# Embedding lookup, three pairwise-interaction ReLU layers and a scoring MLP

A Trainium2 kernel in raw Bass, and a series of changes to it. Each change is traced through the code, then its result is given.

The batch of 1024 rows is cut into 8 tiles of 128; for each tile GpSimd gathers 16 embedding rows per batch row, the Tensor engine transposes them into four `x_ps` buffers and Scalar copies them to `xt`. Vector, GpSimd and Scalar form the pairwise products, nine rounds of column-tiled matmuls contract them in `acc`, and biased ReLUs followed by `sum_z0` and `fold_z0` give the first layer's 16 outputs. Layers 1 and 2 multiply the projections in `p_ps` by the previous layer's outputs into `y`, which Scalar, helped by Vector in `finish`, sums into `h` through `accum_out`; `h` then passes through a two-hidden-layer MLP to `score`. The queues interleave stages of up to five tiles: `over_tiles` issues three tiles, a loop over two pairs and the last tile, and `finish` drains the rest. Counting semaphores, with thresholds computed from the tile index, order the five queues.

## The inputs

The reference program's inputs, by name, type and shape:

~~~text
dense_ctx: float32 [1024, 16]
ids: int32 [1024, 16]
tbl_0: float32 [1000, 256]
tbl_1: float32 [1250, 256]
tbl_2: float32 [1250, 256]
tbl_3: float32 [1000, 256]
tbl_4: float32 [1000, 256]
tbl_5: float32 [1000, 256]
tbl_6: float32 [1250, 256]
tbl_7: float32 [12500, 256]
tbl_8: float32 [1000, 256]
tbl_9: float32 [1250, 256]
tbl_10: float32 [12500, 256]
tbl_11: float32 [1250, 256]
tbl_12: float32 [12500, 256]
tbl_13: float32 [12500, 256]
tbl_14: float32 [12500, 256]
tbl_15: float32 [12500, 256]
W_top1: float32 [64, 512]
b_top1: float32 [512]
W_top2: float32 [512, 256]
b_top2: float32 [256]
W_top3: float32 [256, 1]
L0_rec_Ws: float32 [3, 16, 256]
L0_rec_bs: float32 [3, 16]
~~~

## The kernel

This version passes the check below.

~~~python
from contextlib import ExitStack
import concourse.bass as bass
from concourse import mybir
ALU = mybir.AluOpType
ACT = mybir.ActivationFunctionType
F32 = mybir.dt.float32
I32 = mybir.dt.int32
AX_X = mybir.AxisListType.X
P = 128
B = 1024
F = 16
E = 256
HALVES = E // P
FE = HALVES * P
TILES = B // P
STEPS = F // 2
LAYERS = 3
CTX = 16
H_IN = LAYERS * F + CTX
H1 = 512
H2 = 256
MAIN = [4 * j for j in range(STEPS)]
RING = sum(MAIN[:STEPS - 1])
SLOT = [sum(MAIN[:j]) if j < STEPS - 1 else MAIN[1] + MAIN[2] for j in range(STEPS)]
GROUP = 4
GROUP_SLOT = [SLOT[j] + GROUP * i for j in range(STEPS) for i in range(MAIN[j] // GROUP)]
ROUNDS = len(GROUP_SLOT) // 4
ROUND_STEP = [min(j for j in range(STEPS) if sum(MAIN[:j + 1]) >= 4 * GROUP * (r + 1)) for r in range(ROUNDS)]
DIAG_ROUND = ROUNDS - 2
ODD_ROUND = ROUNDS + 1
N_ROUND = ROUNDS + 2
BANKS = 5
BANK_OF_PRODUCTS = [(0, 0), (0, 1), (1, 0), (1, 1), (2, 0), (2, 1), (3, 1)]
BANK_ROUND = [1, 3, 6, 7, ODD_ROUND]
BANK_COLS = [GROUP * P] * 4 + [2 * P]
SUM_SLOTS = sum(BANK_COLS) // P
POOL_G_FIRST = [0] * STEPS
POOL_G = [0, 0, 1, 1, 2, 2, 3, 2]
POOL_G_LAST = [0, 1, 2, 3, 3, 4, 4, 4]
GATHERED_AT = [[], [], [0], [1, 2], [3], [4], [], [5, 6, 7]]
N_DVE = STEPS
N_POOL = sum(g > 0 for g in POOL_G)
XBANKS = 4
ACC_OF_BANK = [0, 1, 1, 0, 1]
ACC_OF_PT = 0
SETUP_STEPS = 10
SHARED = 6
def pool_features(t):
    if isinstance(t, int) and t in (0, TILES - 1):
        return POOL_G_LAST if t else POOL_G_FIRST
    return POOL_G
def pool_count(t, j):
    if isinstance(t, int) and t == 0:
        return 0
    return N_POOL * (t - 1) + sum(g > 0 for g in pool_features(t)[:j + 1])
def place(r):
    return r if r < DIAG_ROUND else r + 1
def rounds_of(slots):
    return [i // 4 for i, first in enumerate(GROUP_SLOT) if any(first <= s < first + GROUP for s in slots)]
def last_round(slots, before=ROUNDS):
    return place(max(r for r in rounds_of(slots) if r < before))
def build(nc, dense_ctx, ids, tables, W_top1, b_top1, W_top2, b_top2, W_top3, Ws, bs, out):
    with ExitStack() as ctx:
        def sb(name, shape, dt=F32):
            return ctx.enter_context(nc.sbuf_tensor(name, shape, dt))
        def ps(name, shape, dt=F32):
            return ctx.enter_context(nc.psum_tensor(name, shape, dt))
        def sem(name):
            return ctx.enter_context(nc.semaphore(name))
        idx = sb("idx", [P, 2, F], I32)
        rows = sb("rows", [P, F, E])
        xt = sb("xt", [P, 2, F, FE])
        prod = sb("prod", [P, RING, FE])
        diag = sb("diag", [P, F, FE])
        odd = sb("odd", [P, STEPS, FE])
        relu0 = sb("relu0", [P, SUM_SLOTS, P])
        pt = sb("pt", [P, GROUP * P])
        y = sb("y", [P, 2, F // 4, F // 2, 4 * F])
        h = sb("h", [P, 2, P])
        ident = sb("ident", [P, P])
        fold = sb("fold", [P, 2 * F])
        z0_part = sb("z0_part", [P, P])
        second = sb("second", [P, 1])
        w_rows = sb("w_rows", [LAYERS * F, E])
        w0 = sb("w0", [P, HALVES, 2, 2 * F])
        w0_half = sb("w0_half", [P, HALVES, 2 * F])
        w12 = sb("w12", [P, HALVES, 2 * F])
        bias_all = sb("bias_all", [P, LAYERS * F])
        bias_masked = sb("bias_masked", [P, F])
        bias0 = sb("bias0", [P, 1])
        bias0_2nd = sb("bias0_2nd", [P, 1])
        bias_bank = sb("bias_bank", [P, 3])
        vec_rows = sb("vec_rows", [8, P])
        vec = sb("vec", [P, 8])
        w1 = sb("w1", [H_IN, H1])
        w2 = sb("w2", [P, H1 // P, H2])
        h_t = sb("h_t", [H_IN, P])
        hid1 = sb("hid1", [P, H1 // P, P])
        hid2 = sb("hid2", [P, H2 // P, P])
        score = sb("score", [1, B])
        x_ps = [ps(f"x_ps{i}", [P, 2, FE]) for i in range(XBANKS)]
        acc = [ps(f"acc{i}", [P, GROUP * P]) for i in range(2)]
        p_ps = ps("p_ps", [P, F // 4, 2, F, 4])
        mlp = ps("mlp", [P, H1])
        late_banks = [bank[:, :, :].rearrange("p f e -> p (f e)") for bank in x_ps[1:4]]
        idx_loaded = [sem(f"idx_loaded{i}") for i in range(2)]
        ctx_loaded = [sem(f"ctx_loaded{i}") for i in range(2)]
        weights_loaded = sem("weights_loaded")
        rows_landed = [sem(f"rows_landed{j}") for j in range(STEPS)]
        zeroed = sem("zeroed")
        ident_ready = sem("ident_ready")
        setup_turned = sem("setup_turned")
        setup_copied = sem("setup_copied")
        setup_step = sem("setup_step")
        turned = sem("turned")
        copied = sem("copied")
        squared = sem("squared")
        dve_mult = sem("dve_mult")
        pool_mult = sem("pool_mult")
        odd_mult = sem("odd_mult")
        rounds_done = sem("rounds_done")
        projected = sem("projected")
        relued = sem("relued")
        pt_copied = sem("pt_copied")
        z0_summed = sem("z0_summed")
        z0_copied = sem("z0_copied")
        z0_folded = sem("z0_folded")
        z0_ready = sem("z0_ready")
        p_ready = sem("p_ready")
        y_ready = sem("y_ready")
        y_summed = sem("y_summed")
        y_shared = sem("y_shared")
        h_turned = sem("h_turned")
        h_copied = sem("h_copied")
        hid1_ready = sem("hid1_ready")
        hid1_relued = sem("hid1_relued")
        hid2_ready = sem("hid2_ready")
        hid2_relued = sem("hid2_relued")
        zero_ready = sem("zero_ready")
        score_ready = sem("score_ready")
        score_copied = sem("score_copied")
        out_written = sem("out_written")
        ids_t = ids.rearrange("(t p) f -> t p f", p=P)
        ctx_t = dense_ctx.rearrange("(t p) c -> t p c", p=P)
        def need(eng, semaphore, value):
            if not isinstance(value, int) or value > 0:
                eng.wait_ge(semaphore, value)
        def over_tiles(eng, tile):
            for t in range(3):
                tile(t, t % 2)
            with eng.Fori(0, (TILES - 4) // 2) as pair:
                tile(2 * pair + 3, 1)
                tile(2 * pair + 4, 0)
            tile(TILES - 1, (TILES - 1) % 2)
        def loads(t, parity):
            return 8 * (t - parity) + 16
        def scaled(t, layer, half, i):
            if is_last(t):
                return 4 * t + 3 * (layer - 1) + (3 if half else 2 if i >= F // 4 else 1)
            return 4 * t + 2 * (layer - 1) + half + 1
        def slots_of(j, features, others):
            return [SLOT[j] + 2 * j * f + g for f in features for g in others]
        def free_slots(eng, t, j, slots):
            if j == STEPS - 1:
                eng.wait_ge(rounds_done, N_ROUND * t + last_round(slots, before=ROUNDS - 2) + 1)
            elif not is_first(t):
                eng.wait_ge(rounds_done, N_ROUND * (t - 1) + last_round(slots) + 1)
        def is_first(t):
            return isinstance(t, int) and t == 0
        def is_last(t):
            return isinstance(t, int) and t == TILES - 1
        def exists(t):
            return not isinstance(t, int) or 0 <= t < TILES
        def mlp_bank(t):
            if isinstance(t, int) and t >= TILES - 3:
                return late_banks[t - (TILES - 3)]
            return mlp
        def tower(t, c):
            if is_last(t):
                return (late_banks[2], late_banks[0], acc[0], acc[1])[c][:, 0:P]
            return mlp_bank(t)[:, c * P:(c + 1) * P]
        def chunks(t, n, c):
            return n * t + (c + 1 if is_last(t) else n)
        block = ctx.enter_context(nc.Block())
        @block.sync
        def _(sp):
            sp.dma_start(idx[:, 0, :], ids_t[0]).then_inc(idx_loaded[0], 16)
            sp.dma_start(idx[:, 1, :], ids_t[1]).then_inc(idx_loaded[1], 16)
            sp.dma_start(w_rows[:, :], Ws.rearrange("l o e -> (l o) e")).then_inc(weights_loaded, 16)
            sp.dma_start(vec_rows[0:4, :], b_top1.rearrange("(c p) -> c p", p=P)).then_inc(weights_loaded, 16)
            sp.dma_start(vec_rows[4:6, :], b_top2.rearrange("(c p) -> c p", p=P)).then_inc(weights_loaded, 16)
            sp.dma_start(vec_rows[6:8, :], W_top3.rearrange("(c p) o -> c (p o)", p=P)).then_inc(weights_loaded, 16)
            sp.dma_start(bias_all[:, :], bs.rearrange("l o -> (l o)").partition_broadcast(P)).then_inc(weights_loaded, 16)
            sp.dma_start(w1[:, :], W_top1).then_inc(weights_loaded, 16)
            sp.dma_start(w2[:, :, :], W_top2.rearrange("(c p) n -> p c n", p=P)).then_inc(weights_loaded, 16)
            sp.dma_start(h[:, 0, LAYERS * F:H_IN], ctx_t[0]).then_inc(ctx_loaded[0], 16)
            sp.dma_start(h[:, 1, LAYERS * F:H_IN], ctx_t[1]).then_inc(ctx_loaded[1], 16)
            def load_idx(t, parity):
                sp.wait_ge(turned, STEPS * (t - 1))
                sp.dma_start(idx[:, parity, :], ids_t[t]).then_inc(idx_loaded[parity], 16)
            def load_ctx(t, parity):
                sp.wait_ge(h_turned, t - 1)
                sp.dma_start(h[:, parity, LAYERS * F:H_IN], ctx_t[t]).then_inc(ctx_loaded[parity], 16)
            load_idx(2, 0)
            load_idx(3, 1)
            with sp.Fori(0, TILES // 2 - 2) as pair:
                for parity in range(2):
                    load_idx(2 * pair + 4 + parity, parity)
                    load_ctx(2 * pair + 2 + parity, parity)
            load_ctx(TILES - 2, 0)
            load_ctx(TILES - 1, 1)
            sp.wait_ge(score_copied, TILES)
            sp.dma_start(out.rearrange("b o -> o b"), score[:, :]).then_inc(out_written, 16)
            sp.wait_ge(out_written, 16)
        @block.gpsimd
        def _(pool):
            pool.memset(ident[:, :], 0.0).then_inc(zeroed, 1)
            pool.wait_ge(zeroed, 1)
            pool.affine_select(out=ident[:, :], in_=ident[:, :], compare_op=ALU.not_equal, fill=1.0,
                               base=0, pattern=[[-1, P]], channel_multiplier=1).then_inc(ident_ready, 1)
            def gather(parity, j):
                for f in (2 * j, 2 * j + 1):
                    pool.indirect_dma_start(
                        out=rows[:, f, :], out_offset=None, in_=tables[f],
                        in_offset=bass.IndirectOffsetOnAxis(ap=idx[:, parity, f:f + 1], axis=0),
                    ).then_inc(rows_landed[j], 16)
            def multiply(t, parity, j):
                pool.wait_ge(copied, STEPS * t + j + 1)
                n = pool_features(t)[j]
                free_slots(pool, t, j, slots_of(j, (0, 1), range(n)))
                new_x = xt[:, parity, 2 * j:2 * j + 2, :]
                old_x = xt[:, parity, 0:n, :]
                out_ = prod[:, SLOT[j]:SLOT[j] + MAIN[j], :].rearrange("p (f g) e -> p f g e", f=2)[:, :, 0:n, :]
                if n == 1:
                    pool.tensor_tensor(out_[:, :, 0, :], old_x.to_broadcast([P, 2, FE]), new_x,
                                       ALU.mult).then_inc(pool_mult, 1)
                else:
                    pool.tensor_tensor(out_, old_x.unsqueeze(1).to_broadcast([P, 2, n, FE]),
                                       new_x.unsqueeze(2).to_broadcast([P, 2, n, FE]),
                                       ALU.mult).then_inc(pool_mult, 1)
            def multiply_odd(t, parity):
                pool.wait_ge(copied, STEPS * t + STEPS)
                need(pool, rounds_done, N_ROUND * t)
                by_pair = xt[:, parity, :, :].rearrange("p (j two) e -> p j two e", two=2)
                pool.tensor_tensor(odd[:, :, :], by_pair[:, :, 0, :], by_pair[:, :, 1, :],
                                   ALU.mult).then_inc(odd_mult, 1)
            def tile(t, parity):
                for j in range(STEPS):
                    if j == 2 and exists(t + 1):
                        pool.wait_ge(idx_loaded[1 - parity], loads(t + 1, 1 - parity))
                    if pool_features(t)[j]:
                        multiply(t, parity, j)
                    if j == STEPS - 1 and not is_first(t):
                        multiply_odd(t, parity)
                    if exists(t + 1):
                        for g in GATHERED_AT[j]:
                            if is_first(t):
                                pool.wait_ge(turned, g + 1)
                            gather(1 - parity, g)
                if is_first(t):
                    multiply_odd(t, parity)
            pool.wait_ge(idx_loaded[0], 16)
            for j in range(STEPS):
                gather(0, j)
            over_tiles(pool, tile)
        @block.scalar
        def _(act):
            act.wait_ge(setup_step, 2)
            act.wait_ge(setup_turned, 1)
            for half in range(HALVES):
                turned_w = mlp[:, half * 64:half * 64 + LAYERS * F]
                act.copy(w0[:, half, 0, 0:F], turned_w[:, 0:F])
                act.copy(w0[:, half, 1, F:2 * F], turned_w[:, 0:F])
                act.mul(w0_half[:, half, 0:F], turned_w[:, 0:F], 0.5)
                act.copy(w12[:, half, :], turned_w[:, F:3 * F])
            act.copy(vec[:, :], mlp[:, P:P + 8]).then_inc(setup_copied, 1)
            def features(t, parity, j):
                act.wait_ge(turned, STEPS * t + j + 1)
                if j == 0 and exists(t - 2):
                    act.wait_ge(projected, t - 1)
                    act.wait_ge(odd_mult, t - 1)
                act.copy(xt[:, parity, 2 * j:2 * j + 2, :], x_ps[j % XBANKS][:, :, :]).then_inc(copied, 1)
            def squares(t, parity, q):
                if q == 0:
                    need(act, rounds_done, N_ROUND * (t - 1) + DIAG_ROUND + 1 if exists(t - 1) else 0)
                act.wait_ge(copied, STEPS * t + 2 * q + 2)
                act.activation(diag[:, 4 * q:4 * q + 4, :], xt[:, parity, 4 * q:4 * q + 4, :],
                               ACT.Square).then_inc(squared, 1)
            def relu_bank(t, k):
                act.wait_ge(rounds_done, N_ROUND * t + BANK_ROUND[k] + 1)
                if k == 0 and exists(t - 1):
                    act.wait_ge(z0_summed, t)
                n = BANK_COLS[k] // P
                act.activation(relu0[:, GROUP * k:GROUP * k + n, :].rearrange("p n b -> p (n b)"),
                               acc[ACC_OF_BANK[k]][:, 0:BANK_COLS[k]], ACT.Relu,
                               bias=bias_bank[:, max(k - 2, 0):max(k - 2, 0) + 1], scale=2.0).then_inc(relued, 1)
            def copy_pt(t):
                act.wait_ge(projected, t + 1)
                need(act, p_ready, t)
                act.copy(pt[:, :], acc[ACC_OF_PT][:, :]).then_inc(pt_copied, 1)
            def copy_z0_part(t):
                act.wait_ge(z0_summed, t + 1)
                act.copy(z0_part[:, :], mlp[:, 0:P]).then_inc(z0_copied, 1)
            def copy_z0(t, parity):
                act.wait_ge(z0_folded, t + 1)
                act.wait_ge(ctx_loaded[parity], loads(t, parity))
                act.copy(h[:, parity, 0:F], mlp[:, 0:F]).then_inc(z0_ready, 1)
            def sum_layer(t, parity, layer, half, outputs=F // 2):
                for i in range(outputs):
                    if i == 0 or is_last(t) and half == 0 and i == F // 4:
                        act.wait_ge(y_ready, scaled(t, layer, half, i))
                    o = layer * F + half * (F // 2) + i
                    last = act.activation(y[:, half, :, i, :], y[:, half, :, i, :], ACT.Relu,
                                          bias=bias_all[:, o:o + 1], accum_out=h[:, parity, o:o + 1])
                last.then_inc(y_summed, 1)
            def copy_h(t):
                act.wait_ge(h_turned, t + 1)
                act.copy(h_t[:, :], tower(t, 0)[0:H_IN, :]).then_inc(h_copied, 1)
            def relu_hid1(t):
                for c in range(H1 // P):
                    act.wait_ge(hid1_ready, chunks(t, H1 // P, c))
                    act.activation(hid1[:, c, :], tower(t, c), ACT.Relu,
                                   bias=vec[:, c:c + 1]).then_inc(hid1_relued, 1)
            def relu_hid2(t):
                for c in range(H2 // P):
                    act.wait_ge(hid2_ready, chunks(t, H2 // P, c))
                    act.activation(hid2[:, c, :], tower(t, c), ACT.Relu,
                                   bias=vec[:, 4 + c:5 + c]).then_inc(hid2_relued, 1)
            def copy_score(t):
                act.wait_ge(score_ready, t + 1)
                act.copy(score[:, bass.ts(t, P)], tower(t, 2)[0:1, :]).then_inc(score_copied, 1)
            def tile(t, parity):
                one, two, three = exists(t - 1), exists(t - 2), exists(t - 3)
                other = 1 - parity
                features(t, parity, 3)
                features(t, parity, 4)
                if three:
                    copy_h(t - 3)
                if one:
                    relu_bank(t - 1, 2)
                if two:
                    sum_layer(t - 2, parity, 1, 1)
                features(t, parity, 5)
                if three:
                    relu_hid1(t - 3)
                if one:
                    relu_bank(t - 1, 3)
                features(t, parity, 6)
                if one:
                    relu_bank(t - 1, 4)
                features(t, parity, 7)
                if three:
                    relu_hid2(t - 3)
                squares(t, parity, 0)
                if three:
                    copy_score(t - 3)
                if two:
                    sum_layer(t - 2, parity, 2, 0)
                if exists(t + 1):
                    features(t + 1, other, 0)
                squares(t, parity, 1)
                if one:
                    copy_z0_part(t - 1)
                relu_bank(t, 0)
                if two:
                    sum_layer(t - 2, parity, 2, 1)
                if one:
                    copy_z0(t - 1, other)
                if exists(t + 1):
                    features(t + 1, other, 1)
                copy_pt(t)
                squares(t, parity, 2)
                if exists(t + 1):
                    features(t + 1, other, 2)
                relu_bank(t, 1)
                squares(t, parity, 3)
                if one:
                    sum_layer(t - 1, other, 1, 0)
            def finish(t, parity):
                other = 1 - parity
                relu_bank(t, 2)
                sum_layer(t - 1, other, 1, 1, F // 2 - SHARED)
                copy_h(t - 2)
                relu_bank(t, 3)
                relu_bank(t, 4)
                relu_hid1(t - 2)
                sum_layer(t - 1, other, 2, 0)
                sum_layer(t - 1, other, 2, 1, F // 2 - SHARED)
                relu_hid2(t - 2)
                copy_h(t - 1)
                sum_layer(t, parity, 1, 0)
                sum_layer(t, parity, 1, 1, F // 2 - SHARED)
                copy_score(t - 2)
                relu_hid1(t - 1)
                sum_layer(t, parity, 2, 0)
                relu_hid2(t - 1)
                sum_layer(t, parity, 2, 1, F // 2 - SHARED)
                copy_score(t - 1)
                copy_h(t)
                relu_hid1(t)
                relu_hid2(t)
                copy_score(t)
            for j in range(3):
                features(0, 0, j)
            act.wait_ge(setup_step, SETUP_STEPS)
            over_tiles(act, tile)
            finish(TILES - 1, (TILES - 1) % 2)
        @block.vector
        def _(dve):
            dve.memset(w0[:, :, :, :], 0.0).then_inc(setup_step, 1)
            dve.memset(w0_half[:, :, :], 0.0).then_inc(setup_step, 1)
            dve.memset(h[:, :, H_IN:P], 0.0)
            dve.memset(fold[:, F:2 * F], 0.0)
            steps = [2]
            def link(instruction):
                instruction.then_inc(setup_step, 1)
                steps[0] += 1
                dve.wait_ge(setup_step, steps[0])
            dve.wait_ge(ident_ready, 1)
            dve.wait_ge(weights_loaded, 16 * 7)
            link(dve.tensor_reduce(fold[:, 0:F], ident[:, :].rearrange("p (k o) -> p o k", o=F), AX_X, ALU.add))
            link(dve.tensor_reduce(second[:, :], ident[:, :].rearrange("p (k o) -> p k o", o=2 * F)[:, :, F:2 * F],
                                   mybir.AxisListType.XY, ALU.add))
            link(dve.tensor_tensor(bias_masked[:, :], fold[:, 0:F], bias_all[:, 0:F], ALU.mult))
            link(dve.tensor_reduce(bias0[:, :], bias_masked[:, :], AX_X, ALU.add))
            link(dve.tensor_tensor(bias0_2nd[:, :], bias0[:, :], second[:, :], ALU.mult))
            link(dve.tensor_scalar(bias_bank[:, 0:1], bias0[:, :], 2.0, None, ALU.mult))
            link(dve.tensor_tensor(bias_bank[:, 1:2], bias0[:, :], bias0_2nd[:, :], ALU.add))
            link(dve.scalar_tensor_tensor(out=bias_bank[:, 2:3], in0=bias0_2nd[:, :], scalar=-2.0,
                                          in1=bias_bank[:, 0:1], op0=ALU.mult, op1=ALU.add))
            assert steps[0] == SETUP_STEPS
            def multiply(t, parity, j, feature=None):
                dve.wait_ge(copied, STEPS * t + j + 1)
                g0, g1 = pool_features(t)[j], 2 * j
                free_slots(dve, t, j, slots_of(j, (0, 1) if feature is None else (feature,), range(g0, g1)))
                n = g1 - g0
                out_ = prod[:, SLOT[j]:SLOT[j] + MAIN[j], :].rearrange("p (f g) e -> p f g e", f=2)[:, :, g0:g1, :]
                if feature is None:
                    a = xt[:, parity, g0:g1, :].unsqueeze(1).to_broadcast([P, 2, n, FE])
                    b = x_ps[j % XBANKS][:, :, :].unsqueeze(2).to_broadcast([P, 2, n, FE])
                    dve.tensor_tensor(out_, a, b, ALU.mult).then_inc(dve_mult, 1)
                else:
                    b = x_ps[j % XBANKS][:, feature:feature + 1, :].to_broadcast([P, n, FE])
                    dve.tensor_tensor(out_[:, feature, :, :], xt[:, parity, g0:g1, :], b, ALU.mult).then_inc(dve_mult, 1)
            def copy_z0_part(t):
                dve.wait_ge(z0_summed, t + 1)
                dve.tensor_copy(z0_part[:, :], mlp[:, 0:P]).then_inc(z0_copied, 1)
            def copy_z0(t, parity):
                dve.wait_ge(z0_folded, t + 1)
                dve.wait_ge(ctx_loaded[parity], loads(t, parity))
                dve.tensor_copy(h[:, parity, 0:F], mlp[:, 0:F]).then_inc(z0_ready, 1)
            def scale_layer(t, parity, layer, half):
                if layer == 1 and half == 0:
                    dve.wait_ge(z0_ready, t + 1)
                    dve.wait_ge(p_ready, t + 1)
                if layer == 1:
                    need(dve, y_summed, 4 * t - 1 + half if exists(t - 1) else 0)
                    if half == 1 and is_last(t):
                        dve.wait_ge(y_shared, 2)
                if layer == 2 and half == 0:
                    dve.wait_ge(y_summed, 4 * t + 2)
                    if isinstance(t, int) and t >= TILES - 2:
                        dve.wait_ge(y_shared, 2 * (t - (TILES - 2)) + 1)
                n = F // 4 if is_last(t) and half == 0 else F // 2
                for i in range(0, F // 2, n):
                    o = half * (F // 2) + i
                    a = p_ps[:, :, layer - 1, o:o + n, :].rearrange("p c o i -> p c (o i)")
                    b = h[:, parity, (layer - 1) * F:layer * F]
                    dve.tensor_tensor(y[:, half, :, i:i + n, :].rearrange("p c o (i g) -> p c (o i) g", g=F),
                                      a.unsqueeze(3).to_broadcast([P, F // 4, n * 4, F]),
                                      b.unsqueeze(1).unsqueeze(1).to_broadcast([P, F // 4, n * 4, F]),
                                      ALU.mult).then_inc(y_ready, 1)
            def share_layer(t, parity, layer):
                dve.wait_ge(zero_ready, 1)
                dve.wait_ge(y_ready, scaled(t, layer, 1, F // 2))
                for i in range(F // 2 - SHARED, F // 2):
                    o = layer * F + F // 2 + i
                    last = dve.scalar_tensor_tensor(out=y[:, 1, :, i, :], in0=y[:, 1, :, i, :],
                                                    scalar=bias_all[:, o:o + 1],
                                                    in1=zero.unsqueeze(1).to_broadcast([P, F // 4, 4 * F]),
                                                    op0=ALU.add, op1=ALU.max, accum_out=h[:, parity, o:o + 1])
                last.then_inc(y_shared, 1)
            def tile(t, parity):
                one, two = exists(t - 1), exists(t - 2)
                other = 1 - parity
                if two:
                    scale_layer(t - 2, parity, 1, 1)
                multiply(t, parity, 1)
                multiply(t, parity, 2)
                multiply(t, parity, 3)
                if two:
                    scale_layer(t - 2, parity, 2, 0)
                multiply(t, parity, 4)
                if two:
                    scale_layer(t - 2, parity, 2, 1)
                multiply(t, parity, 5)
                multiply(t, parity, 6)
                if is_last(t):
                    multiply(t, parity, 7, 0)
                if one:
                    scale_layer(t - 1, other, 1, 0)
                if not is_last(t):
                    multiply(t, parity, 7, 0)
                multiply(t, parity, 7, 1)
            def finish(t, parity):
                other = 1 - parity
                dve.memset(zero, 0.0).then_inc(zero_ready, 1)
                scale_layer(t - 1, other, 1, 1)
                share_layer(t - 1, other, 1)
                scale_layer(t - 1, other, 2, 0)
                copy_z0_part(t)
                scale_layer(t - 1, other, 2, 1)
                copy_z0(t, parity)
                share_layer(t - 1, other, 2)
                scale_layer(t, parity, 1, 0)
                scale_layer(t, parity, 1, 1)
                share_layer(t, parity, 1)
                scale_layer(t, parity, 2, 0)
                scale_layer(t, parity, 2, 1)
                share_layer(t, parity, 2)
            zero = x_ps[0][:, 0, 0:1]
            over_tiles(dve, tile)
            finish(TILES - 1, (TILES - 1) % 2)
        @block.tensor
        def _(pe):
            pe.wait_ge(weights_loaded, 16 * 7)
            pe.wait_ge(ident_ready, 1)
            for half in range(HALVES):
                pe.transpose(mlp[:, half * 64:half * 64 + LAYERS * F], w_rows[:, half * P:(half + 1) * P],
                             ident[0:LAYERS * F, 0:LAYERS * F])
            pe.transpose(mlp[:, P:P + 8], vec_rows[:, :], ident[0:8, 0:8]).then_inc(setup_turned, 1)
            def turn(t, j):
                pe.wait_ge(rows_landed[j], 32 * t + 32)
                if j >= XBANKS or exists(t - 1):
                    before = t if j >= XBANKS else t - 1
                    jb = (j - XBANKS) % STEPS
                    pe.wait_ge(copied, STEPS * before + jb + 1)
                    if jb > 0:
                        pe.wait_ge(dve_mult, N_DVE * before + (jb if jb < STEPS - 1 else N_DVE))
                for f in range(2):
                    for half in range(HALVES):
                        last = pe.transpose(x_ps[j % XBANKS][:, f, half * P:(half + 1) * P],
                                            rows[:, 2 * j + f, half * P:(half + 1) * P], ident[:, :])
                last.then_inc(turned, 1)
            def bank_free(t, k):
                if k == 0:
                    need(pe, relued, BANKS * (t - 1) + 4 if exists(t - 1) else 0)
                elif k == 1:
                    need(pe, relued, BANKS * t)
                elif k == 2:
                    pe.wait_ge(relued, BANKS * t + 2)
                elif k == 3:
                    pe.wait_ge(pt_copied, t + 1)
                elif k == 4:
                    pe.wait_ge(relued, BANKS * t + 3)
            def contract(t, k, second_half, groups, weights, cols):
                for half in range(HALVES):
                    for c in range(4):
                        last = pe.matmul(acc[ACC_OF_BANK[k]][32 * c:32 * c + 32, 0:cols], weights[:, half, :],
                                         groups[c][:, :, half * P:(half + 1) * P],
                                         start=(not second_half and half == 0),
                                         stop=((second_half or k == BANKS - 1) and half == HALVES - 1),
                                         tile_position=(0, 32 * c))
                last.then_inc(rounds_done, 1)
            def product_round(t, r):
                j = ROUND_STEP[r]
                bank, second_half = BANK_OF_PRODUCTS[r]
                pe.wait_ge(dve_mult, N_DVE * t + (N_DVE if r == ROUNDS - 1 else j))
                need(pe, pool_mult, pool_count(t, j))
                if not second_half:
                    bank_free(t, bank)
                groups = [prod[:, GROUP_SLOT[4 * r + c]:GROUP_SLOT[4 * r + c] + GROUP, :] for c in range(4)]
                contract(t, bank, second_half, groups, w0[:, :, second_half, :], GROUP * P)
            def diag_round(t):
                pe.wait_ge(squared, 4 * t + 4)
                bank_free(t, 3)
                contract(t, 3, 0, [diag[:, 4 * c:4 * c + 4, :] for c in range(4)], w0_half, GROUP * P)
            def odd_round(t):
                pe.wait_ge(odd_mult, t + 1)
                bank_free(t, 4)
                contract(t, 4, 0, [odd[:, 2 * c:2 * c + 2, :] for c in range(4)], w0[:, :, 0, :], 2 * P)
            def project(t, parity):
                pe.wait_ge(copied, STEPS * t + STEPS)
                pe.wait_ge(relued, BANKS * t + 1)
                for half in range(HALVES):
                    for c in range(4):
                        last = pe.matmul(acc[ACC_OF_PT][32 * c:32 * c + 32, :], w12[:, half, :],
                                         xt[:, parity, 4 * c:4 * c + 4, half * P:(half + 1) * P],
                                         start=(half == 0), stop=(half == HALVES - 1), tile_position=(0, 32 * c))
                last.then_inc(projected, 1)
            def turn_pt(t):
                pe.wait_ge(pt_copied, t + 1)
                need(pe, y_ready, 4 * t)
                for i in range(4):
                    last = pe.transpose(p_ps[:, :, :, :, i].rearrange("p c l o -> p (c l o)"),
                                        pt[:, i * P:(i + 1) * P], ident[:, :])
                last.then_inc(p_ready, 1)
            def sum_z0(t):
                pe.wait_ge(relued, BANKS * (t + 1))
                if exists(t - 2):
                    pe.wait_ge(score_copied, t - 2 if is_last(t) else t - 1)
                for n in range(SUM_SLOTS):
                    c = n % 4
                    last = pe.matmul(mlp[32 * c:32 * c + 32, 0:P], fold[:, :], relu0[:, n, :],
                                     start=(n < 4), stop=(n >= SUM_SLOTS - 4), tile_position=(0, 32 * c))
                last.then_inc(z0_summed, 1)
            def fold_z0(t):
                pe.wait_ge(z0_copied, t + 1)
                pe.matmul(mlp[:, 0:F], z0_part[:, :], fold[:, 0:F], start=True, stop=True).then_inc(z0_folded, 1)
            def turn_h(t, parity, newest):
                pe.wait_ge(ctx_loaded[parity], loads(t, parity))
                pe.wait_ge(y_summed, 4 * t + 4)
                if isinstance(t, int) and t >= TILES - 2:
                    pe.wait_ge(y_shared, 2 * (t - (TILES - 2)) + 2)
                if mlp_bank(t) is mlp:
                    pe.wait_ge(z0_ready, newest + 1)
                pe.transpose(tower(t, 0), h[:, parity, :], ident[:, :]).then_inc(h_turned, 1)
            def top1(t):
                pe.wait_ge(h_copied, t + 1)
                for c in range(H1 // P):
                    pe.matmul(tower(t, c), w1[:, c * P:(c + 1) * P], h_t[:, :],
                              start=True, stop=True).then_inc(hid1_ready, 1)
            def top2(t):
                for m in range(H2 // P):
                    for c in range(H1 // P):
                        if m == 0:
                            pe.wait_ge(hid1_relued, chunks(t, H1 // P, c))
                        last = pe.matmul(tower(t, m), w2[:, c, m * P:(m + 1) * P], hid1[:, c, :],
                                         start=(c == 0), stop=(c == H1 // P - 1))
                    last.then_inc(hid2_ready, 1)
            def top3(t):
                for c in range(H2 // P):
                    pe.wait_ge(hid2_relued, chunks(t, H2 // P, c))
                    last = pe.matmul(tower(t, 2)[0:1, :], vec[:, 6 + c:7 + c], hid2[:, c, :],
                                     start=(c == 0), stop=(c == H2 // P - 1))
                last.then_inc(score_ready, 1)
            def tile(t, parity):
                one, two, three = exists(t - 1), exists(t - 2), exists(t - 3)
                turn(t, 3)
                turn(t, 4)
                if one:
                    product_round(t - 1, 6)
                turn(t, 5)
                if three:
                    top1(t - 3)
                turn(t, 6)
                if one:
                    odd_round(t - 1)
                if three:
                    top2(t - 3)
                turn(t, 7)
                product_round(t, 0)
                if three:
                    top3(t - 3)
                if exists(t + 1):
                    turn(t + 1, 0)
                if one:
                    sum_z0(t - 1)
                product_round(t, 1)
                if one:
                    turn_pt(t - 1)
                product_round(t, 2)
                if one:
                    fold_z0(t - 1)
                if exists(t + 1):
                    turn(t + 1, 1)
                project(t, parity)
                if exists(t + 1):
                    turn(t + 1, 2)
                product_round(t, 3)
                product_round(t, 4)
                if two and not is_last(t):
                    turn_h(t - 2, parity, t - 1)
                diag_round(t)
                if not is_last(t):
                    product_round(t, 5)
            def finish(t, parity):
                product_round(t, 5)
                product_round(t, 6)
                turn_h(t - 2, parity, t - 1)
                odd_round(t)
                top1(t - 2)
                sum_z0(t)
                top2(t - 2)
                fold_z0(t)
                turn_pt(t)
                top3(t - 2)
                turn_h(t - 1, 1 - parity, t)
                top1(t - 1)
                top2(t - 1)
                top3(t - 1)
                turn_h(t, parity, t)
                top1(t)
                top2(t)
                top3(t)
            for j in range(3):
                turn(0, j)
            pe.wait_ge(setup_copied, 1)
            pe.wait_ge(setup_step, SETUP_STEPS)
            over_tiles(pe, tile)
            finish(TILES - 1, (TILES - 1) % 2)
_TABLES = [f"tbl_{f}" for f in range(F)]
_INS = ["dense_ctx", "ids", *_TABLES, "W_top1", "b_top1", "W_top2", "b_top2", "W_top3", "L0_rec_Ws", "L0_rec_bs"]
def kernel(**inputs):
    import numpy as np
    import concourse.bacc as bacc
    from concourse.bass_utils import run_bass_kernel_spmd
    nc = bacc.Bacc("TRN2", target_bir_lowering=False, num_devices=1)
    arrays, args = {}, {}
    for name in _INS:
        a = np.ascontiguousarray(inputs[name])
        arrays[f"in_{name}"] = a
        args[name] = nc.dram_tensor(f"in_{name}", a.shape, mybir.dt.from_np(a.dtype), kind="ExternalInput").ap()
    out = nc.dram_tensor("out", (B, 1), F32, kind="ExternalOutput").ap()
    build(nc, args["dense_ctx"], args["ids"], [args[n] for n in _TABLES], args["W_top1"], args["b_top1"],
          args["W_top2"], args["b_top2"], args["W_top3"], args["L0_rec_Ws"], args["L0_rec_bs"], out)
    r = run_bass_kernel_spmd(nc, [arrays], core_ids=[0])
    return r.results[0]["out"]
~~~

## The check

Each version is built for the chip and then run in the instruction-level simulator with its race detector on. The run must end, and the outputs must be finite and agree with the reference within bounds. A version can fail by a data race (a PSUM bank conflict among them), a semaphore race, a deadlock, NaN or inf, wrong values, a read of memory that it has not written, or a refusal by the build. The simulator fills memory that was never written with NaN and refuses most reads of bytes that still belong to an earlier tile.

## Change 1, to the kernel above

This one passes the check and is taken as given; some later changes start from it.

~~~diff
--- before.py
+++ after.py
@@ -76,6 +76,7 @@
         relu0 = sb("relu0", [P, SUM_SLOTS, P])
         pt = sb("pt", [P, GROUP * P])
         y = sb("y", [P, 2, F // 4, F // 2, 4 * F])
+        p_sb = sb("p_sb", [P, F // 4, 2, F, 4])
         h = sb("h", [P, 2, P])
         ident = sb("ident", [P, P])
         fold = sb("fold", [P, 2 * F])
@@ -127,6 +128,8 @@
         z0_folded = sem("z0_folded")
         z0_ready = sem("z0_ready")
         p_ready = sem("p_ready")
+        p_copied = sem("p_copied")
+        y_begun = sem("y_begun")
         y_ready = sem("y_ready")
         y_summed = sem("y_summed")
         y_shared = sem("y_shared")
~~~

## Change 2, on top of change 1

~~~diff
--- before.py
+++ after.py
@@ -45,6 +45,7 @@
 ACC_OF_PT = 0
 SETUP_STEPS = 10
 SHARED = 6
+ACT_G = 6
 def pool_features(t):
     if isinstance(t, int) and t in (0, TILES - 1):
         return POOL_G_LAST if t else POOL_G_FIRST
@@ -268,15 +269,16 @@
             over_tiles(pool, tile)
         @block.scalar
         def _(act):
-            act.wait_ge(setup_step, 2)
-            act.wait_ge(setup_turned, 1)
-            for half in range(HALVES):
-                turned_w = mlp[:, half * 64:half * 64 + LAYERS * F]
-                act.copy(w0[:, half, 0, 0:F], turned_w[:, 0:F])
-                act.copy(w0[:, half, 1, F:2 * F], turned_w[:, 0:F])
-                act.mul(w0_half[:, half, 0:F], turned_w[:, 0:F], 0.5)
-                act.copy(w12[:, half, :], turned_w[:, F:3 * F])
-            act.copy(vec[:, :], mlp[:, P:P + 8]).then_inc(setup_copied, 1)
+            def copy_weights():
+                act.wait_ge(setup_step, 2)
+                act.wait_ge(setup_turned, 1)
+                for half in range(HALVES):
+                    turned_w = mlp[:, half * 64:half * 64 + LAYERS * F]
+                    act.copy(w0[:, half, 0, 0:F], turned_w[:, 0:F])
+                    act.copy(w0[:, half, 1, F:2 * F], turned_w[:, 0:F])
+                    act.mul(w0_half[:, half, 0:F], turned_w[:, 0:F], 0.5)
+                    act.copy(w12[:, half, :], turned_w[:, F:3 * F])
+                act.copy(vec[:, :], mlp[:, P:P + 8]).then_inc(setup_copied, 1)
             def features(t, parity, j):
                 act.wait_ge(turned, STEPS * t + j + 1)
                 if j == 0 and exists(t - 2):
@@ -308,7 +310,25 @@
                 act.wait_ge(z0_folded, t + 1)
                 act.wait_ge(ctx_loaded[parity], loads(t, parity))
                 act.copy(h[:, parity, 0:F], mlp[:, 0:F]).then_inc(z0_ready, 1)
+            def copy_p(t):
+                act.wait_ge(p_ready, t + 1)
+                act.copy(p_sb[:, :, :, :, :], p_ps[:, :, :, :, :]).then_inc(p_copied, 1)
+            def begin_layer(t, parity, layer):
+                if layer == 1:
+                    act.wait_ge(z0_ready, t + 1)
+                    act.wait_ge(p_copied, t + 1)
+                else:
+                    act.wait_ge(y_summed, 4 * t + 2)
+                    if isinstance(t, int) and t >= TILES - 2:
+                        act.wait_ge(y_shared, 2 * (t - (TILES - 2)) + 1)
+                a = p_sb[:, :, layer - 1, :, :].rearrange("p c (h o) i -> p h c (o i)", h=2)
+                by_g = y[:, :, :, :, :].rearrange("p h c o (i g) -> p h c (o i) g", g=F)
+                for g in range(ACT_G):
+                    z_g = h[:, parity, (layer - 1) * F + g:(layer - 1) * F + g + 1]
+                    last = act.mul(by_g[:, :, :, :, g], a, z_g)
+                last.then_inc(y_begun, 1)
             def sum_layer(t, parity, layer, half, outputs=F // 2):
+                act.wait_ge(y_begun, 2 * t + layer)
                 for i in range(outputs):
                     if i == 0 or is_last(t) and half == 0 and i == F // 4:
                         act.wait_ge(y_ready, scaled(t, layer, half, i))
@@ -343,6 +363,7 @@
                     relu_bank(t - 1, 2)
                 if two:
                     sum_layer(t - 2, parity, 1, 1)
+                    begin_layer(t - 2, parity, 2)
                 features(t, parity, 5)
                 if three:
                     relu_hid1(t - 3)
@@ -369,9 +390,12 @@
                     sum_layer(t - 2, parity, 2, 1)
                 if one:
                     copy_z0(t - 1, other)
+                    copy_p(t - 1)
                 if exists(t + 1):
                     features(t + 1, other, 1)
                 copy_pt(t)
+                if one:
+                    begin_layer(t - 1, other, 1)
                 squares(t, parity, 2)
                 if exists(t + 1):
                     features(t + 1, other, 2)
@@ -386,13 +410,17 @@
                 copy_h(t - 2)
                 relu_bank(t, 3)
                 relu_bank(t, 4)
+                begin_layer(t - 1, other, 2)
                 relu_hid1(t - 2)
                 sum_layer(t - 1, other, 2, 0)
                 sum_layer(t - 1, other, 2, 1, F // 2 - SHARED)
                 relu_hid2(t - 2)
                 copy_h(t - 1)
+                copy_p(t)
+                begin_layer(t, parity, 1)
                 sum_layer(t, parity, 1, 0)
                 sum_layer(t, parity, 1, 1, F // 2 - SHARED)
+                begin_layer(t, parity, 2)
                 copy_score(t - 2)
                 relu_hid1(t - 1)
                 sum_layer(t, parity, 2, 0)
@@ -405,6 +433,7 @@
                 copy_score(t)
             for j in range(3):
                 features(0, 0, j)
+            copy_weights()
             act.wait_ge(setup_step, SETUP_STEPS)
             over_tiles(act, tile)
             finish(TILES - 1, (TILES - 1) % 2)
@@ -475,6 +504,7 @@
                                       ALU.mult).then_inc(y_ready, 1)
             def share_layer(t, parity, layer):
                 dve.wait_ge(zero_ready, 1)
+                dve.wait_ge(y_begun, 2 * t + layer)
                 dve.wait_ge(y_ready, scaled(t, layer, 1, F // 2))
                 for i in range(F // 2 - SHARED, F // 2):
                     o = layer * F + F // 2 + i
@@ -526,12 +556,12 @@
             finish(TILES - 1, (TILES - 1) % 2)
         @block.tensor
         def _(pe):
-            pe.wait_ge(weights_loaded, 16 * 7)
-            pe.wait_ge(ident_ready, 1)
-            for half in range(HALVES):
-                pe.transpose(mlp[:, half * 64:half * 64 + LAYERS * F], w_rows[:, half * P:(half + 1) * P],
-                             ident[0:LAYERS * F, 0:LAYERS * F])
-            pe.transpose(mlp[:, P:P + 8], vec_rows[:, :], ident[0:8, 0:8]).then_inc(setup_turned, 1)
+            def turn_weights():
+                pe.wait_ge(weights_loaded, 16 * 7)
+                for half in range(HALVES):
+                    pe.transpose(mlp[:, half * 64:half * 64 + LAYERS * F], w_rows[:, half * P:(half + 1) * P],
+                                 ident[0:LAYERS * F, 0:LAYERS * F])
+                pe.transpose(mlp[:, P:P + 8], vec_rows[:, :], ident[0:8, 0:8]).then_inc(setup_turned, 1)
             def turn(t, j):
                 pe.wait_ge(rows_landed[j], 32 * t + 32)
                 if j >= XBANKS or exists(t - 1):
~~~

The change adds `copy_p` and `begin_layer` to the Scalar queue, with waits on `y_begun`, and wraps the weight setup in `copy_weights` and `turn_weights`. Two things are to be checked: whether `setup_turned` reaches the count that `copy_weights` awaits, and whether `begin_layer` and `scale_layer` write disjoint elements of `y` or are ordered where they overlap.

`setup_turned` is incremented inside `turn_weights`. The Tensor function runs `turn(0, j)` three times, waits for `setup_copied` and `setup_step`, and enters `over_tiles(pe, tile)`; `turn_weights` is only defined, so the count stays 0 against the 1 that `copy_weights` awaits. `begin_layer` writes columns g = 0 to 5 of `y` while `scale_layer` still writes all 16, so six columns have two unordered writers.

An earlier fault decides. The diff drops `pe.wait_ge(ident_ready, 1)` from the head of the Tensor queue. Its first transpose, in `turn(0, j)`, reads `ident` once `rows_landed[j]` reaches 32, two gathers of 16. `ident` is written by `pool.affine_select`, whose completion raises `ident_ready`. The Trainium skill's GPSIMD page states that a Pool instruction's completion gates what waits on its own semaphore and does not hold back the next Pool instruction. The gathers' counts do not order that write, so the read of `ident` races with it. This is met first, since `copy_weights` stands behind three `features` calls that need these turns.

Verdict: it fails with a data race.

Result: the version failed with a data race.

~~~text
RaceCondition: Single-core race (core 0)
READ(ident) without proper synchronization with prior op WRITE(ident) which is Pool instruction #7, but this READ is only synchronized with Pool instructions through #5.
Prior Instruction I-125 :  PL TensorScalarAffineSelect out=[dt.float32@ident_set:[[128, 128], [1, 128]]] in=[R[Pool_val_1065353216_126], dt.float32@ident_set:[[128, 128], [1, 128]]] base=0 pattern=[[-1, 128]] channel_multiplier=1 compare_op=AluOpType.not_equal fill_value=nan  update:S[ident_ready]++1
Current Instruction I-1819 :  PE Matmult wait:S[rows_landed0]>=32 out=[dt.float32@x_ps0_set:[[512, 128], [1, 128]]] in=[dt.float32@ident_set:[[128, 128], [1, 128]], dt.float32@rows_set:[[4096, 128], [1, 128]]] start_tensor_calc=True stop_tensor_calc=True is_transpose=True tile_size=(128, 128) tile_position=(0, 0) 
~~~

## Change 3, on top of change 1

~~~diff
--- before.py
+++ after.py
@@ -45,6 +45,7 @@
 ACC_OF_PT = 0
 SETUP_STEPS = 10
 SHARED = 6
+ACT_G = 4
 def pool_features(t):
     if isinstance(t, int) and t in (0, TILES - 1):
         return POOL_G_LAST if t else POOL_G_FIRST
@@ -268,15 +269,16 @@
             over_tiles(pool, tile)
         @block.scalar
         def _(act):
-            act.wait_ge(setup_step, 2)
-            act.wait_ge(setup_turned, 1)
-            for half in range(HALVES):
-                turned_w = mlp[:, half * 64:half * 64 + LAYERS * F]
-                act.copy(w0[:, half, 0, 0:F], turned_w[:, 0:F])
-                act.copy(w0[:, half, 1, F:2 * F], turned_w[:, 0:F])
-                act.mul(w0_half[:, half, 0:F], turned_w[:, 0:F], 0.5)
-                act.copy(w12[:, half, :], turned_w[:, F:3 * F])
-            act.copy(vec[:, :], mlp[:, P:P + 8]).then_inc(setup_copied, 1)
+            def copy_weights():
+                act.wait_ge(setup_step, 2)
+                act.wait_ge(setup_turned, 1)
+                for half in range(HALVES):
+                    turned_w = mlp[:, half * 64:half * 64 + LAYERS * F]
+                    act.copy(w0[:, half, 0, 0:F], turned_w[:, 0:F])
+                    act.copy(w0[:, half, 1, F:2 * F], turned_w[:, 0:F])
+                    act.mul(w0_half[:, half, 0:F], turned_w[:, 0:F], 0.5)
+                    act.copy(w12[:, half, :], turned_w[:, F:3 * F])
+                act.copy(vec[:, :], mlp[:, P:P + 8]).then_inc(setup_copied, 1)
             def features(t, parity, j):
                 act.wait_ge(turned, STEPS * t + j + 1)
                 if j == 0 and exists(t - 2):
@@ -308,7 +310,25 @@
                 act.wait_ge(z0_folded, t + 1)
                 act.wait_ge(ctx_loaded[parity], loads(t, parity))
                 act.copy(h[:, parity, 0:F], mlp[:, 0:F]).then_inc(z0_ready, 1)
+            def copy_p(t):
+                act.wait_ge(p_ready, t + 1)
+                act.copy(p_sb[:, :, :, :, :], p_ps[:, :, :, :, :]).then_inc(p_copied, 1)
+            def begin_layer(t, parity, layer):
+                if layer == 1:
+                    act.wait_ge(z0_ready, t + 1)
+                    act.wait_ge(p_copied, t + 1)
+                else:
+                    act.wait_ge(y_summed, 4 * t + 2)
+                    if isinstance(t, int) and t >= TILES - 2:
+                        act.wait_ge(y_shared, 2 * (t - (TILES - 2)) + 1)
+                a = p_sb[:, :, layer - 1, :, :].rearrange("p c (h o) i -> p h c (o i)", h=2)
+                by_g = y[:, :, :, :, :].rearrange("p h c o (i g) -> p h c (o i) g", g=F)
+                for g in range(ACT_G):
+                    z_g = h[:, parity, (layer - 1) * F + g:(layer - 1) * F + g + 1]
+                    last = act.mul(by_g[:, :, :, :, g], a, z_g)
+                last.then_inc(y_begun, 1)
             def sum_layer(t, parity, layer, half, outputs=F // 2):
+                act.wait_ge(y_begun, 2 * t + layer)
                 for i in range(outputs):
                     if i == 0 or is_last(t) and half == 0 and i == F // 4:
                         act.wait_ge(y_ready, scaled(t, layer, half, i))
@@ -343,6 +363,7 @@
                     relu_bank(t - 1, 2)
                 if two:
                     sum_layer(t - 2, parity, 1, 1)
+                    begin_layer(t - 2, parity, 2)
                 features(t, parity, 5)
                 if three:
                     relu_hid1(t - 3)
@@ -369,9 +390,12 @@
                     sum_layer(t - 2, parity, 2, 1)
                 if one:
                     copy_z0(t - 1, other)
+                    copy_p(t - 1)
                 if exists(t + 1):
                     features(t + 1, other, 1)
                 copy_pt(t)
+                if one:
+                    begin_layer(t - 1, other, 1)
                 squares(t, parity, 2)
                 if exists(t + 1):
                     features(t + 1, other, 2)
@@ -386,13 +410,17 @@
                 copy_h(t - 2)
                 relu_bank(t, 3)
                 relu_bank(t, 4)
+                begin_layer(t - 1, other, 2)
                 relu_hid1(t - 2)
                 sum_layer(t - 1, other, 2, 0)
                 sum_layer(t - 1, other, 2, 1, F // 2 - SHARED)
                 relu_hid2(t - 2)
                 copy_h(t - 1)
+                copy_p(t)
+                begin_layer(t, parity, 1)
                 sum_layer(t, parity, 1, 0)
                 sum_layer(t, parity, 1, 1, F // 2 - SHARED)
+                begin_layer(t, parity, 2)
                 copy_score(t - 2)
                 relu_hid1(t - 1)
                 sum_layer(t, parity, 2, 0)
@@ -405,6 +433,7 @@
                 copy_score(t)
             for j in range(3):
                 features(0, 0, j)
+            copy_weights()
             act.wait_ge(setup_step, SETUP_STEPS)
             over_tiles(act, tile)
             finish(TILES - 1, (TILES - 1) % 2)
@@ -455,7 +484,7 @@
             def scale_layer(t, parity, layer, half):
                 if layer == 1 and half == 0:
                     dve.wait_ge(z0_ready, t + 1)
-                    dve.wait_ge(p_ready, t + 1)
+                    dve.wait_ge(p_copied, t + 1)
                 if layer == 1:
                     need(dve, y_summed, 4 * t - 1 + half if exists(t - 1) else 0)
                     if half == 1 and is_last(t):
@@ -468,13 +497,14 @@
                 for i in range(0, F // 2, n):
                     o = half * (F // 2) + i
                     a = p_ps[:, :, layer - 1, o:o + n, :].rearrange("p c o i -> p c (o i)")
-                    b = h[:, parity, (layer - 1) * F:layer * F]
-                    dve.tensor_tensor(y[:, half, :, i:i + n, :].rearrange("p c o (i g) -> p c (o i) g", g=F),
-                                      a.unsqueeze(3).to_broadcast([P, F // 4, n * 4, F]),
-                                      b.unsqueeze(1).unsqueeze(1).to_broadcast([P, F // 4, n * 4, F]),
+                    b = h[:, parity, (layer - 1) * F + ACT_G:layer * F]
+                    out_ = y[:, half, :, i:i + n, :].rearrange("p c o (i g) -> p c (o i) g", g=F)[:, :, :, ACT_G:F]
+                    dve.tensor_tensor(out_, a.unsqueeze(3).to_broadcast([P, F // 4, n * 4, F - ACT_G]),
+                                      b.unsqueeze(1).unsqueeze(1).to_broadcast([P, F // 4, n * 4, F - ACT_G]),
                                       ALU.mult).then_inc(y_ready, 1)
             def share_layer(t, parity, layer):
                 dve.wait_ge(zero_ready, 1)
+                dve.wait_ge(y_begun, 2 * t + layer)
                 dve.wait_ge(y_ready, scaled(t, layer, 1, F // 2))
                 for i in range(F // 2 - SHARED, F // 2):
                     o = layer * F + F // 2 + i
~~~

The change has the Scalar engine copy `p_ps` to `p_sb` and form the first `ACT_G` columns of `y`, leaves `scale_layer` the rest, and moves the weight copies later. Two things are to be checked: whether `begin_layer` overwrites `y` only after `sum_layer` and `share_layer` finish with its old contents, and whether `turn_pt` rewrites `p_ps` only after `copy_p` and `scale_layer` have read it.

`begin_layer(t - 1, other, 1)` waits for `p_copied` at t. `copy_p(t - 1)` follows `sum_layer(t - 2, parity, 2, 1)`, and the Trainium skill's PSUM page gives Scalar's queue as strict FIFO with increments firing on completion, so that sum is done. Layer 2 waits for `y_summed` at 4t + 2, the second layer-1 sum; tiles 6 and 7 add `y_shared` at 1 and 3. For tile 7's layer 1, `share_layer(t - 1, other, 2)` makes `y_shared` 2. `turn_h` of tile 6 waits for 2, and `copy_h(t - 1)`, which waits for that turn, precedes `begin_layer(t, parity, 1)`. Every old reader has finished.

`turn_pt(t)` waits for `y_ready` at 4t. The previous tile's four `scale_layer` calls supply 4t − 3 to 4t, and the first of them waits for `p_copied` at t. Reaching 4t means `copy_p` and all four Vector reads are over, and the two engines never share the bank.

`copy_weights` follows three `features` calls whose turns stand behind the weight transposes and themselves wait only for gathered rows, so setup completes.

Verdict: it passes the check.

Result: the version passed the check.

## Change 4, on top of change 3

~~~diff
--- before.py
+++ after.py
@@ -556,12 +556,12 @@
             finish(TILES - 1, (TILES - 1) % 2)
         @block.tensor
         def _(pe):
-            pe.wait_ge(weights_loaded, 16 * 7)
-            pe.wait_ge(ident_ready, 1)
-            for half in range(HALVES):
-                pe.transpose(mlp[:, half * 64:half * 64 + LAYERS * F], w_rows[:, half * P:(half + 1) * P],
-                             ident[0:LAYERS * F, 0:LAYERS * F])
-            pe.transpose(mlp[:, P:P + 8], vec_rows[:, :], ident[0:8, 0:8]).then_inc(setup_turned, 1)
+            def turn_weights():
+                pe.wait_ge(weights_loaded, 16 * 7)
+                for half in range(HALVES):
+                    pe.transpose(mlp[:, half * 64:half * 64 + LAYERS * F], w_rows[:, half * P:(half + 1) * P],
+                                 ident[0:LAYERS * F, 0:LAYERS * F])
+                pe.transpose(mlp[:, P:P + 8], vec_rows[:, :], ident[0:8, 0:8]).then_inc(setup_turned, 1)
             def turn(t, j):
                 pe.wait_ge(rows_landed[j], 32 * t + 32)
                 if j >= XBANKS or exists(t - 1):
@@ -598,6 +598,9 @@
             def product_round(t, r):
                 j = ROUND_STEP[r]
                 bank, second_half = BANK_OF_PRODUCTS[r]
+                if is_first(t) and r == 0:
+                    pe.wait_ge(setup_copied, 1)
+                    pe.wait_ge(setup_step, SETUP_STEPS)
                 pe.wait_ge(dve_mult, N_DVE * t + (N_DVE if r == ROUNDS - 1 else j))
                 need(pe, pool_mult, pool_count(t, j))
                 if not second_half:
@@ -726,10 +729,10 @@
                 top1(t)
                 top2(t)
                 top3(t)
+            pe.wait_ge(ident_ready, 1)
             for j in range(3):
                 turn(0, j)
-            pe.wait_ge(setup_copied, 1)
-            pe.wait_ge(setup_step, SETUP_STEPS)
+            turn_weights()
             over_tiles(pe, tile)
             finish(TILES - 1, (TILES - 1) % 2)
 _TABLES = [f"tbl_{f}" for f in range(F)]
~~~

The change moves the Tensor engine's weight transposes behind the first three `turn` calls and its setup waits into the first `product_round`. Two things are to be checked: whether every Tensor read of `w0`, `w0_half`, `w12`, `vec` and `fold` follows the waits on `setup_copied` and `setup_step`, and whether `turn_weights` and `copy_weights` can both finish from their places in the two queues.

After `ident_ready` the Tensor queue holds three `turn(0, j)` calls, `turn_weights()`, then tile 0's `turn(t, 3)` to `turn(t, 7)` and `product_round(t, 0)`. Turns read `rows` and `ident`; `turn_weights` reads `w_rows` and `vec_rows` after `weights_loaded` reaches 7 × 16 = 112. At t = 0, r = 0, `product_round` waits for `setup_copied` at 1 and `setup_step` at 10 before `contract`. Vector supplies 2 memset and 8 `link` increments, and `setup_copied` rides on the last of nine Scalar instructions in a strict FIFO queue. `diag_round`, `project`, `sum_z0`, `fold_z0` and `top3` are all queued later, so every setup buffer is complete when read.

The three opening turns fill `x_ps` 0 to 2 and wait only for gathered rows; `turn_weights` then raises `setup_turned` to 1. Scalar passes three `features` at `turned` 1 to 3 and reaches `copy_weights`, whose other wait, `setup_step` at 2, comes from Vector's memsets. `turn(t, 7)` needs `copied` at 4, from a `features` behind `copy_weights`, but `turn_weights` precedes that turn. The queues close no circle.

Verdict: it passes the check.

Result: the version passed the check.

## Change 5, on top of change 3

~~~diff
--- before.py
+++ after.py
@@ -45,7 +45,7 @@
 ACC_OF_PT = 0
 SETUP_STEPS = 10
 SHARED = 6
-ACT_G = 4
+ACT_G = 6
 def pool_features(t):
     if isinstance(t, int) and t in (0, TILES - 1):
         return POOL_G_LAST if t else POOL_G_FIRST
@@ -556,12 +556,12 @@
             finish(TILES - 1, (TILES - 1) % 2)
         @block.tensor
         def _(pe):
-            pe.wait_ge(weights_loaded, 16 * 7)
-            pe.wait_ge(ident_ready, 1)
-            for half in range(HALVES):
-                pe.transpose(mlp[:, half * 64:half * 64 + LAYERS * F], w_rows[:, half * P:(half + 1) * P],
-                             ident[0:LAYERS * F, 0:LAYERS * F])
-            pe.transpose(mlp[:, P:P + 8], vec_rows[:, :], ident[0:8, 0:8]).then_inc(setup_turned, 1)
+            def turn_weights():
+                pe.wait_ge(weights_loaded, 16 * 7)
+                for half in range(HALVES):
+                    pe.transpose(mlp[:, half * 64:half * 64 + LAYERS * F], w_rows[:, half * P:(half + 1) * P],
+                                 ident[0:LAYERS * F, 0:LAYERS * F])
+                pe.transpose(mlp[:, P:P + 8], vec_rows[:, :], ident[0:8, 0:8]).then_inc(setup_turned, 1)
             def turn(t, j):
                 pe.wait_ge(rows_landed[j], 32 * t + 32)
                 if j >= XBANKS or exists(t - 1):
@@ -598,6 +598,9 @@
             def product_round(t, r):
                 j = ROUND_STEP[r]
                 bank, second_half = BANK_OF_PRODUCTS[r]
+                if is_first(t) and r == 0:
+                    pe.wait_ge(setup_copied, 1)
+                    pe.wait_ge(setup_step, SETUP_STEPS)
                 pe.wait_ge(dve_mult, N_DVE * t + (N_DVE if r == ROUNDS - 1 else j))
                 need(pe, pool_mult, pool_count(t, j))
                 if not second_half:
@@ -726,10 +729,10 @@
                 top1(t)
                 top2(t)
                 top3(t)
+            pe.wait_ge(ident_ready, 1)
             for j in range(3):
                 turn(0, j)
-            pe.wait_ge(setup_copied, 1)
-            pe.wait_ge(setup_step, SETUP_STEPS)
+            turn_weights()
             over_tiles(pe, tile)
             finish(TILES - 1, (TILES - 1) % 2)
 _TABLES = [f"tbl_{f}" for f in range(F)]
~~~

The change raises `ACT_G` from 4 to 6 and moves the weight transposes and setup waits later in the Tensor queue. Two things are to be checked: whether `begin_layer` and `scale_layer` together write each element of `y` exactly once before `sum_layer` reads it, and whether the waits in the first `product_round` precede every matmul that uses a setup buffer.

`y` has 2 × 4 × 8 × 64 = 4096 elements per partition, each 64 being 4 i by 16 g. `begin_layer` runs g = 0 to 5, and each `act.mul` writes 2 × 4 × 32 = 256 elements: 1536. `scale_layer` writes `[:, :, :, ACT_G:F]`, g = 6 to 15, 4 × 32 × 10 = 1280 per half: 2560. Together that is 4096 without overlap, and `b` holds the matching ten columns of `h`. The last tile splits half 0 into two pieces of four outputs, covering the same 1280. `sum_layer` waits for `y_begun` at 2t + layer, raised by the sixth multiplication, and for `y_ready` at `scaled(t, layer, half, i)`, so both writers are done.

In tile 0 `one` and `three` are false, so after `turn_weights()` come five turns, reading `rows` and `ident`, and then `product_round(t, 0)`. Its waits, `setup_copied` at 1 and `setup_step` at 10, stand before `contract` first reads `w0`. `project`, `diag_round`, `sum_z0`, `fold_z0` and `top3` are queued behind it, so `w12`, `w0_half`, `fold` and `vec` are ready too.

Verdict: it passes the check.

Result: the version passed the check.
